# A change to a kernel

A Trainium2 kernel in raw Bass. Each change is traced through the code before it is run; then its result is given, and at the end why.

## The inputs

From the reference program:

~~~python
kernel_name = 'mk_xattn_seq_d4_seqx_r4_f4b385'
~~~

The reference program's inputs, by name, type and shape:

~~~text
x: float32 [8, 112, 256]
ctx_768: float32 [8, 375, 192]
mask_BxS_bf0: bool [8, 112]
mask_BxS2_bf0: bool [8, 375]
L0_xattn_Wq1: float32 [256, 1024]
L0_xattn_Wk1: float32 [256, 1024]
L0_xattn_Wv1: float32 [256, 1024]
L0_xattn_Wo1: float32 [1024, 256]
L0_xattn_bo1: float32 [256]
L0_xattn_Wq2: float32 [256, 1024]
L0_xattn_Wk2: float32 [192, 1024]
L0_xattn_Wv2: float32 [192, 1024]
L0_xattn_Wo2: float32 [1024, 256]
L0_xattn_bo2: float32 [256]
L0_xattn_Wp: float32 [256, 2048]
L0_xattn_bp: float32 [2048]
L0_xattn_Wf: float32 [1024, 256]
L0_xattn_bf: float32 [256]
L0_xattn_g1: float32 [256]
L0_xattn_b1: float32 [256]
L0_xattn_g2: float32 [256]
L0_xattn_b2: float32 [256]
L0_xattn_g3: float32 [256]
L0_xattn_b3: float32 [256]
L1_xattn_wq1: float32 [256, 1024]
L1_xattn_wk1: float32 [256, 1024]
L1_xattn_wv1: float32 [256, 1024]
L1_xattn_wo1: float32 [1024, 256]
L1_xattn_bo1: float32 [256]
L1_xattn_wq2: float32 [256, 1024]
L1_xattn_wk2: float32 [192, 1024]
L1_xattn_wv2: float32 [192, 1024]
L1_xattn_wo2: float32 [1024, 256]
L1_xattn_bo2: float32 [256]
L1_xattn_w_ff1: float32 [256, 2048]
L1_xattn_b_ff1: float32 [2048]
L1_xattn_w_ff2: float32 [1024, 256]
L1_xattn_b_ff2: float32 [256]
L1_xattn_ln1_g: float32 [256]
L1_xattn_ln1_b: float32 [256]
L1_xattn_ln2_g: float32 [256]
L1_xattn_ln2_b: float32 [256]
L1_xattn_ln3_g: float32 [256]
L1_xattn_ln3_b: float32 [256]
L2_xattn_Wq: float32 [256, 1024]
L2_xattn_Wk: float32 [192, 1024]
L2_xattn_Wv: float32 [192, 1024]
L2_xattn_Wo: float32 [1024, 256]
L2_xattn_bo: float32 [256]
L2_xattn_gamma: float32 [256]
L2_xattn_beta: float32 [256]
L3_xattn_ln1_w: float32 [256]
L3_xattn_ln1_b: float32 [256]
L3_xattn_qkv_w: float32 [256, 768]
L3_xattn_qkv_b: float32 [768]
L3_xattn_proj_w: float32 [256, 256]
L3_xattn_proj_b: float32 [256]
L3_xattn_ln2_w: float32 [256]
L3_xattn_ln2_b: float32 [256]
L3_xattn_q_w: float32 [256, 256]
L3_xattn_q_b: float32 [256]
L3_xattn_k_w: float32 [192, 256]
L3_xattn_k_b: float32 [256]
L3_xattn_v_w: float32 [192, 256]
L3_xattn_v_b: float32 [256]
L3_xattn_out_w: float32 [256, 256]
L3_xattn_out_b: float32 [256]
L3_xattn_ln3_w: float32 [256]
L3_xattn_ln3_b: float32 [256]
L3_xattn_mlp1_w: float32 [256, 1024]
L3_xattn_mlp1_b: float32 [1024]
L3_xattn_mlp2_w: float32 [1024, 256]
L3_xattn_mlp2_b: float32 [256]
~~~

## The kernel

This version passes the check below. Parts that the changes do not touch are left out, as marked.

~~~python
from collections import namedtuple
from contextlib import ExitStack
import numpy as np
import concourse.bass as bass
from concourse import mybir
B, T, C = 8, 112, 256
S2, E = 375, 192
SP = S2 + 1
KM = S2 // 3
H = 16
PAIR = 2 * T
NPAIR = B // 2
CHUNK = 4 * T
EPS = 1e-5
MASKED = -1e38
NP_, WQ = 4, 512
# ... lines 17 to 19 left out
        follow=0.5, v_first=0.4, ahead=7.9, ahead_direct=8, before=0.9, open_step=0.2, v_head=1.9,
# ... lines 21 to 24 left out
        sp=dict(w=-1),
# ... lines 26 to 28 left out
        follow=0.4, v_first=0.8, ahead=2, ahead_direct=8.5, before=99, open_step=0.7, v_head=3.3,
# ... lines 30 to 33 left out
        sp=dict(w=-1),
# ... lines 35 to 37 left out
        follow=0.4, v_first=0.4, ahead=7, ahead_direct=8.3, before=0.9, open_step=0.3, v_head=1.4,
# ... lines 39 to 42 left out
        sp=dict(w=-1),
# ... lines 44 to 46 left out
        follow=0.4, v_first=0.4, ahead=2, ahead_direct=8, before=99, open_step=0.7, v_head=3.3,
# ... lines 48 to 51 left out
        sp=dict(w=-1),
# ... lines 53 to 56 left out
def make_stages():
    W = 1024
    L0s = dict(i=0, self_=True, small=False, ln=0, res=0, q=(0, 0, W), k=(1, 0, W), v=(2, 0, W), o=(3, 0, C),
               loop_items=((5, 4), (6, 5)), end_items=((4, 0),), qscale=0.125, escale=1.0, nscale=1.0)
    L0c = dict(i=1, self_=False, small=False, ln=1, res=1, q=(0, 0, W), k=(4, 0, W), v=(5, 0, W), o=(1, 0, C),
               loop_items=((8, 2), (9, 3)), end_items=((10, 0),), qscale=0.125, escale=1.0, nscale=1.0)
    L1s = dict(i=2, self_=True, small=False, ln=3, res=3, q=(4, 0, W), k=(5, 0, W), v=(1, 0, W), o=(2, 0, C),
               loop_items=((16, 0), (17, 3)), end_items=((15, 4),), qscale=0.125, escale=1.0, nscale=1.0)
    L1c = dict(i=3, self_=False, small=False, ln=4, res=4, q=(4, 0, W), k=(0, 0, W), v=(3, 0, W), o=(5, 0, C),
               loop_items=((19, 1), (20, 2)), end_items=((21, 4),), qscale=0.125, escale=1.0, nscale=1.0)
# ... lines 67 to 75 stand in the diff
FFS = {
    1: FF(2, 3, 0, 2, 2, 0, "erf", ((11, 4), (12, 5), (13, 1))),
# ... lines 78 to 81 left out
FIRST_CHUNKS = 12
N_LN = 10
Ev = namedtuple("Ev", "kind st a b par batch n seg prev", defaults=(None,) * 7)
def affine(c0, c1=0):
# ... lines 86 to 92 stand in the diff
        self.G = 4 if st.self_ else 1
        self.NU = H // self.G
        self.HPT = 4 if st.small else 2
        self.NT = H // self.HPT
        self.M = 32 if st.small else 64
        self.keys = T if st.self_ else S2
        self.KT = 1 if st.self_ else 3
        self.krows = T if st.self_ else KM
# ... lines 101 to 106 stand in the diff
    base = {"u": [0], "k": [0], "q": [0], "v": [0], "a": [0], "m": [0]}
    for s, sh in zip(stages, shapes):
        base["u"].append(base["u"][-1] + B * sh.NU)
        base["k"].append(base["k"][-1] + sh.NT * (NPAIR if s.self_ else B))
        base["q"].append(base["q"][-1] + sh.NT * NPAIR)
        base["v"].append(base["v"][-1] + sh.NV * B)
        base["a"].append(base["a"][-1] + sh.NO * B)
        base["m"].append(base["m"][-1] + (B if s.small else 0))
    def first_pieces(st):
        sh = shapes[st.i]
# ... lines 117 to 119 left out
        vs = [Ev("v", st, a=hf, b=m, batch=b0) for hf in range(sh.VH) for m in range(sh.KT)]
# ... lines 121 to 123 left out
    def pair_events(st, last):
        sh = shapes[st.i]
        tm = time_of(st)
        out = []
        def put(time, kind, **kw):
            out.append((time, Ev(kind, st, **kw)))
        for par in range(2):
# ... lines 131 to 143 stand in the diff
            put(end + 1 + tm["lnt"], "lnt", a=st.res + 1, par=par, batch=me)
            if st.i == 0:
# ... lines 146 to 178 left out
    def opening(st, direct):
        sh, tm = shapes[st.i], time_of(st)
        qs, ks, vs = first_pieces(st)
# ... lines 182 to 188 left out
                late += [(max(due - tm["before"], .05 + tm["open_step"] * t) + .15 * n, e) for n, e in enumerate(tile)]
        if direct:
            early += vs
        else:
# ... lines 193 to 201 stand in the diff
    def load(st, item, slot):
        return [Ev("w", st, a=item, b=slot, batch=affine(c)) for c in range(4)]
# ... lines 204 to 220 left out
    for st in stages:
# ... lines 222 to 228 left out
        final = pair_events(st, True) + left
        after = stages[st.i + 1] if st.i + 1 < len(stages) else None
# ... lines 231 to 237 stand in the diff
        drain = L + time_of(st)["LA"] + .85
        if bias_next:
            final.append((drain + 5, bias_next))
        if direct:
            final += [(L - .5, src_first)]
            step = time_of(st)["follow"]
            final += in_turn(qk, L + .2, step) + in_turn(v_first, max(drain, L + .2 + step * (len(qk) - 2)), time_of(st)["v_first"])
            segs.append((3, 4, final))
            continue
        ff = FFS[st.i]
# ... lines 248 to 281 left out
        sh = shapes[e.st.i]
        b0, b1 = e.batch or (0, 0)
        if e.kind in ("q", "k", "qk"):
# ... lines 285 to 287 left out
        elif e.kind in ("wo", "ff2", "lnt"):
# ... lines 289 to 296 left out
    for p0, p1, timed in segs:
        events = [e for _, e in sorted(timed, key=lambda x: x[0])]
# ... lines 299 to 305 left out
        before = {k: affine(made[k] - made_here[k] * p0 * looped, made_here[k] * looped) for k in made}
# ... lines 307 to 350 left out
def program(nc, x_in, ctxT, wts, lnp, bo, bff, bsm, lo_rows, mask_s, mask_x, out):
    F32, F32R, I32, U8 = mybir.dt.float32, mybir.dt.float32r, mybir.dt.int32, mybir.dt.uint8
    ACT, ALU, AX = mybir.ActivationFunctionType, mybir.AluOpType, mybir.AxisListType
    stages, shapes, base, segments, item_done = build_schedule()
    with ExitStack() as ctx:
        def sb(name, shape, dt=F32):
            return ctx.enter_context(nc.sbuf_tensor(name, shape, dt))
        def sem(name):
            return ctx.enter_context(nc.semaphore(name))
        x = sb("x", [T, B, C])
# ... lines 361 to 369 stand in the diff
        src = sb("src", [128, 3 * SP], F32R)
        craw = V[:, 2, 0:2 * SP].rearrange("p (k n) -> p k n", k=2)
# ... lines 372 to 375 left out
        mask_words = sb("mask_words", [T, 2, SP // 4], I32)
        maskf = cst[0:T, 0:2, :]
# ... lines 378 to 384 stand in the diff
        ve, rstd, mhalf = sb("ve", [T, 2]), sb("rstd", [T, 2]), sb("mhalf", [T, 1])
        ctx_split = nc.dram_tensor("ctx_split", [B, 128, 3 * SP], F32).ap()
        def bank(name):
            return ctx.enter_context(nc.psum_tensor(name, [128, 512], F32))
        pS = [bank("pS0"), bank("pS1")]
# ... lines 390 to 403 left out
        consts_in = sem("consts_in")
        x_in_sem = sem("x_in_sem")
        bo_in = sem("bo_in")
        craw_in = sem("craw_in")
        ctx_out = sem("ctx_out")
        src_in = sem("src_in")
        mask_in = [sem("mask_in0"), sem("mask_in1")]
        wraw_in = [sem("wraw_in%d" % i) for i in range(4)]
        out_done = sem("out_done")
        const_ready = sem("const_ready")
        ident0 = sem("ident0")
        w_hi, w_lo = sem("w_hi"), sem("w_lo")
        ctx_hi, ctx_lo = sem("ctx_hi"), sem("ctx_lo")
        ctx_lo2 = sem("ctx_lo2")
        pieces = sem("pieces")
        scored = sem("scored")
        maxed = sem("maxed")
        masked, rawmaxed = sem("masked"), sem("rawmaxed")
        exped = sem("exped")
        recip = sem("recip")
        normed = sem("normed")
        transposed = sem("transposed")
# ... lines 426 to 435 stand in the diff
        res_tmp, x_ready = sem("res_tmp"), sem("x_ready")
        ln_stats, ln_mv = sem("ln_stats"), sem("ln_mv")
        ln_ve, ln_rstd = sem("ln_ve"), sem("ln_rstd")
        ln_h = sem("ln_h")
        hT_hi_ready, ln_full, hT_ready = sem("hT_hi_ready"), sem("ln_full"), sem("hT_ready")
        mask_f, mask_ready = sem("mask_f"), sem("mask_ready")
        block = ctx.enter_context(nc.Block())
        def unit(e, p, u=None):
            sh = shapes[e.st.i]
            u = e.a if u is None else u
            return at(affine(base["u"][e.st.i] + e.par * sh.NU + u, 2 * sh.NU), p)
        def unit_ring(e, u=None):
            return (e.a if u is None else u) % 4
        def of_batch(e, p, per):
            return at(affine(per * e.batch[0], per * e.batch[1]), p)
        def k_tiles_before(e, p):
            sh = shapes[e.st.i]
            step = sh.NT if e.st.self_ else 2 * sh.NT
            off = 0 if e.st.self_ else e.par * sh.NT
            return at(affine(base["k"][e.st.i] + off, step), p)
        def wait(eng, s, n):
# ... lines 457 to 469 stand in the diff
            return 512 * parity if e.st.small and not e.st.self_ else 0
        def bank_of(e):
            return e.n[0] % 2
# ... lines 473 to 501 stand in the diff
        def _(sp):
# ... lines 503 to 509 stand in the diff
            def emit(e, p):
# ... lines 511 to 530 stand in the diff
                            sp.dma_start(src[:, h * n:(h + 1) * n].bitcast(F32),
                                         ctx_split[bass.ds(of_batch(e, p, 1), 1), :, h * n:(h + 1) * n]
# ... lines 533 to 549 stand in the diff
                    sp.wait_ge(x_ready, 8 * e.a + e.batch[0] + 1)
                    b = e.batch[0]
                    sp.dma_start(out[:, b, :], x[:, b, :]).then_inc(out_done, 16)
                if e.kind == "bo":
                    sp.wait_ge(x_ready, 8 * (e.a - 1))
                    sp.dma_start(bo_b[:, e.a % 2, :], bo[e.a:e.a + 1, :].broadcast_to([T, C])).then_inc(bo_in, 16)
            walk(sp, emit, "sp")
            sp.wait_ge(out_done, 16 * B)
        @block.tensor
        def _(pe):
            def mm(o, l, r, first, last):
                return nc.tensor.matmul(o, l, r, start=first, stop=last)
            def accumulate(o, passes):
# ... lines 563 to 569 stand in the diff
                    if n != affine(0):
                        wait(pe, done[name], at(n, p))
            seen = set()
            def weights_ready(item):
                if item not in seen:
                    seen.add(item)
                    pe.wait_ge(w_lo, item_done[item])
            pe.wait_ge(const_ready, 1)
            def emit(e, p):
# ... lines 579 to 606 left out
                elif e.kind == "v":
# ... lines 608 to 612 left out
                    if st.self_:
                        a = [[src[:, (hl * 2 + k) * T:(hl * 2 + k + 1) * T] for hl in range(2)] for k in range(2)]
                        passes = []
                        for k in range(2):
                            passes += [(a[k][0], wv[k][0]), (a[k][0], wv[k][1]), (a[k][1], wv[k][0])]
                    else:
# ... lines 619 to 644 stand in the diff
                    wait(pe, pt_ready, U - 1)
                    for i in range(sh.G * sh.KT):
                        lhsT = P[0:T, unit_ring(e), i * sh.krows:(i + 1) * sh.krows]
                        ins = nc.tensor.transpose(pT[e.a % 2][0:sh.krows, i * T:(i + 1) * T], lhsT, ident[0:T, 0:T])
                    ins.then_inc(transposed, 1)
                elif e.kind == "av":
                    U = unit(e, p)
# ... lines 652 to 674 stand in the diff
                    piece_start(e, p)
                    slot, col, ks = st.o
                    passes = []
# ... lines 678 to 688 left out
                elif e.kind in ("ffg", "ffa"):
# ... lines 690 to 699 left out
                    accumulate(pG[bank_of(e)][:, 0:CHUNK], passes).then_inc(pieces, 1)
                elif e.kind == "ff2":
                    ff = FFS[st.i]
                    weights_ready(FF_ITEMS[st.i][2])
# ... lines 704 to 710 stand in the diff
                        hi, lo = w_view(ff.out, 0, t * C, C), w_view(ff.out, 1, t * C, C)
                        passes += [(gh[:, t, a], hi), (gh[:, t, a], lo), (gl[:, t, a], hi)]
                    accumulate(pG[bank_of(e)][0:T, 0:C], passes).then_inc(pieces, 1)
# ... lines 714 to 740 stand in the diff
                g = pG[bank_of(e)] if e.n is not None and e.kind != "w" else None
                if e.kind == "w":
                    buf, view = raw(e)
                    act.wait_ge(wraw_in[buf], at(raw_count(e), p))
# ... lines 745 to 759 stand in the diff
                        wait(act, attended, base["u"][st.i])
                        if st.i == 1:
                            act.wait_ge(ctx_lo2, B)
                            act.wait_ge(ctx_lo, B)
                    else:
                        per = sh.NU // sh.VH
# ... lines 766 to 810 left out
                elif e.kind == "ffg":
# ... lines 812 to 820 left out
                    else:
                        wait(act, hid_lo, N - 1)
                        o = PT[:, N % 2, :]
                        if N % 16 < 2:
                            act.wait_ge(attended, base["u"][st.i + 1])
                    fn = ACT.Gelu if ff.act == "erf" else ACT.Gelu_apprx_tanh
                    act.activation(o, g[:, 0:CHUNK], fn, bias=bff_sb[:, col:col + 1]).then_inc(gelu_ready, 1)
# ... lines 828 to 834 stand in the diff
                col = at(affine(e.batch[0] * WQ, e.batch[1] * WQ), p)
                dve.wait_ge(w_hi, at(e.n, p, 1))
                dve.tensor_tensor(W[:, e.b, 1, bass.ds(col, WQ)], view, W[:, e.b, 0, bass.ds(col, WQ)].bitcast(F32),
                                  ALU.subtract).then_inc(w_lo, 1)
# ... lines 839 to 880 stand in the diff
                dve.wait_ge(bo_in, 16 * (e.a + 1) if e.a else 32)
                wait(dve, x_ready, r)
                dve.tensor_tensor(tmp[0:T, :], ps, bo_b[:, e.a % 2, :], ALU.add).then_inc(res_tmp, 1)
                dve.wait_ge(res_tmp, r + 1)
                dve.tensor_tensor(xb, xb, tmp[0:T, :], ALU.add).then_inc(x_ready, 1)
            def emit(e, p):
                st = e.st
                sh = shapes[st.i]
                isp = e.n is not None and e.kind != "w"
# ... lines 890 to 913 stand in the diff
                            ps = ps.rearrange("p (g n) -> p g n", g=sh.G)
                        dve.tensor_reduce(nmax[:, r, 0:sh.G], ps, AX.X, ALU.max, negate=True).then_inc(maxed, 1)
# ... lines 916 to 924 stand in the diff
                            mk = maskf[:, side(e):side(e) + 1, 0:T].broadcast_to([T, 4, T])
                            dve.tensor_tensor(po, ps.rearrange("p (g n) -> p g n", g=4), mk, ALU.add).then_inc(masked, 1)
# ... lines 927 to 978 left out
                elif e.kind in ("ffg", "ffa"):
# ... lines 980 to 985 left out
                    if ff.value is not None:
                        dve.wait_ge(pieces, at(e.n, p, 1))
                        if e.b == 0 and e.a == 0:
                            dve.wait_ge(attended, base["u"][st.i + 1])
                        col = ff.bias + e.a
# ... lines 991 to 1004 stand in the diff
            pool.memset(ident[:, :], 0.0).then_inc(ident0, 1)
# ... lines 1006 to 1009 left out
                               base=0, pattern=[[-1, T]], channel_multiplier=1).then_inc(ident0, 1)
# ... lines 1011 to 1040 stand in the diff
                        ins = pool.tensor_scalar(o, o, rinv[:, r, i:i + 1], st.nscale, ALU.mult, ALU.mult)
                    ins.then_inc(normed, 1)
                elif e.kind == "ln0":
                    rstd_of(e, p, 0)
                elif e.kind in ("wo", "ff2") and e.a < N_LN - 1:
# ... lines 1046 to 1066 stand in the diff
                        pool.tensor_scalar(mf, mf, 1.0, 1.0, ALU.mult, ALU.mult).then_inc(mask_ready, 1)
            walk(pool, emit, "pool")
# ... lines 1069 to 1125 left out
    lo_rows = (np.arange(128) % 32 >= 16).astype(np.float32).reshape(128, 1)
# ... lines 1127 to 1140 left out
~~~

## The check

Each version is built for the chip and then run in the instruction-level simulator with its race detector on. The run must end, and the outputs must be finite and agree with the reference within bounds. A version can fail by a data race, a semaphore race, a deadlock, NaN or inf, wrong values, a read of memory that it has not written, or a refusal by the build. The simulator fills memory that was never written with NaN and refuses most reads of bytes that still belong to an earlier tile. The race detector takes semaphore waits and drains, with what follows from them, as order. Queue order serves between TensorE's matmuls and transposes, except in the row-tile case below; on another engine it does not order a compute instruction's write after an earlier compute instruction's read, whatever the distance. It also counts as data races, when nothing orders them, two engines on one PSUM bank and 32-partition quadrant, reads included; two matmuls from different row tiles of one tiling mode into one bank and quadrant; and two Pool instructions in which different Q7 cores both read or both write the same 16 partitions, the cores being counted from each operand's start partition. A wait on an engine's compute instruction covers its earlier compute instructions. Most reads of SBUF or PSUM bytes last written under another tensor's name are refused, padding included.

## Change 1, to the kernel above

~~~diff
--- before.py
+++ after.py
@@ -67,9 +67,9 @@
     L2c = dict(i=4, self_=False, small=False, ln=6, res=6, q=(0, 0, W), k=(3, 0, W), v=(5, 0, W), o=(1, 0, C),
                loop_items=((26, 2), (27, 4)), end_items=(), qscale=1.0, escale=1.0, nscale=0.125)
     L3s = dict(i=5, self_=True, small=True, ln=7, res=7, q=(2, 0, W), k=(2, 512, W), v=(4, 0, 512), o=(4, 1024, C),
-               loop_items=((29, 3), (28, 0)), end_items=(), qscale=1.0, escale=0.25, nscale=1.0)
+               loop_items=((29, 3), (28, 0)), end_items=(), qscale=1.0, escale=0.125, nscale=1.0)
     L3c = dict(i=6, self_=False, small=True, ln=8, res=8, q=(0, 0, 512), k=(3, 0, 512), v=(3, 1024, 512),
-               o=(0, 1024, C), loop_items=((30, 5), (31, 1)), end_items=(), qscale=1.0, escale=0.25, nscale=1.0)
+               o=(0, 1024, C), loop_items=((30, 5), (31, 1)), end_items=(), qscale=1.0, escale=0.125, nscale=1.0)
     head = {1: ((7, 1),), 2: ((14, 2),), 3: ((18, 5),), 4: ((25, 1),)}
     return [Stage(head_items=head.get(s["i"], ()), **s) for s in (L0s, L0c, L1s, L1c, L2c, L3s, L3c)]
 FF = namedtuple("FF", "value gate out ln res bias act early")
@@ -86,7 +86,7 @@
     return (c0, c1)
 def at(c, p, plus=0):
     return c[0] + plus + c[1] * p if c[1] else c[0] + plus
-DONE_KINDS = {"q": "q_lo", "qk": "k_lo", "k": "k_lo", "v": "v_ready", "wo": "x_ready", "ff2": "x_ready", "lnt": "hT_ready",
+DONE_KINDS = {"q": "q_ready", "qk": "k_ready", "k": "k_ready", "v": "v_ready", "wo": "x_ready", "ff2": "x_ready", "lnt": "hT_ready",
               "ffg": "gelu_ready", "ffa": "hid_ready"}
 class Shape:
     def __init__(self, st):
@@ -101,6 +101,18 @@
         self.VH = H * self.M // 512
         self.NV = self.VH * self.KT
         self.NO = 1 if st.small else 2
+    def heads(self, u):
+        if self.G == 1:
+            return [(u // self.HPT, u % self.HPT)]
+        if self.HPT == 2:
+            return [(4 * (u // 2) + j, u % 2) for j in range(4)]
+        return [(j, u) for j in range(4)]
+    def last_unit(self, t):
+        if self.G == 1:
+            return (t * self.HPT + self.HPT - 1) | 1
+        return 2 * (t // 4) + 1 if self.HPT == 2 else 3
+    def last_tile(self, u):
+        return max(t for v in (u, u + 1) for t, _ in self.heads(v))
 def build_schedule():
     stages = make_stages()
     shapes = [Shape(s) for s in stages]
@@ -131,13 +143,16 @@
             t0 = par * sh.NU
             me, nxt, nxt_pair = affine(par, 2), affine(par + 1, 2), affine(1, 1)
             for u in range(sh.NU):
-                put(t0 + u, "scores", a=u, par=par, batch=me)
-                put(t0 + u + 1, "norm", a=u, par=par, batch=me)
+                if u % 2 == 0:
+                    put(t0 + u, "duo", a=u, par=par, batch=me)
+                put(t0 + u - .5 * (u % 2), "scores", a=u, par=par, batch=me)
+                put(t0 + u + 1 - .4 * (u % 2), "norm", a=u, par=par, batch=me)
                 put(t0 + u + tm["LT"] + tm["trans"], "trans", a=u, par=par, batch=me)
-                put(t0 + u + tm["LA"] + .8, "av", a=u, par=par, batch=me)
+                if u % 2 == 1:
+                    put(t0 + u + tm["LA"] + .3, "av", a=u, par=par, batch=me)
                 per = sh.NU // sh.NO
                 if u % per == per - 1:
-                    put(t0 + u + tm["LA"] + .85, "ao", a=u // per, par=par, batch=me)
+                    put(t0 + u + tm["LA"] + .4, "ao", a=u // per, par=par, batch=me)
             end = t0 + sh.NU - 1 + tm["LA"]
             put(end + 1 + tm["wo"], "wo", a=st.res, b=st.res < N_LN - 1, par=par, batch=me)
             put(end + 1 + tm["lnh"], "lnh", a=st.res + 1, par=par, batch=me)
@@ -193,9 +208,7 @@
             late += [(tm["v_head"] + tm["v_head_step"] * n, e) for n, e in enumerate(vs)]
         return early, late
     def preparations(st):
-        zero = [Ev("zero", st, batch=affine(0))] if st.small and st.self_ else []
-        mask = [Ev("mask", st, par=0, batch=affine(0))] if st.small else []
-        return zero + mask
+        return [Ev("mask", st, par=0, batch=affine(0))] if st.small else []
     def in_turn(events, t0=0.0, step=1.0):
         return [(t0 + step * i, e) for i, e in enumerate(events)]
     segs = []
@@ -231,7 +244,7 @@
         direct = st.i not in FFS
         follow, opening_late = opening(after, direct) if after else ([], [])
         follow = (preparations(after) if after else []) + follow
-        qk = [e for e in follow if e.kind in ("qk", "q", "k", "zero", "mask")]
+        qk = [e for e in follow if e.kind in ("qk", "q", "k", "mask")]
         v_first = [e for e in follow if e.kind == "v"]
         src_first = Ev("src", after, batch=affine(0)) if after else None
         bias_next = Ev("bo", st, a=st.res + 2, par=0, batch=affine(0)) if st.res + 2 < N_LN else None
@@ -361,9 +374,10 @@
         hT_hi, hT_lo = sb("hT_hi", [128, 2, B * T], F32R), sb("hT_lo", [128, 2, B * T], F32R)
         W = sb("W", [128, 6, 2, 2048], F32R)
         wraw = sb("wraw", [128, 2, WQ])
-        KS = sb("KS", [128, H, SP], F32R)
+        KF = sb("KF", [128, 8, SP])
         V = sb("V", [128, 3, 1024])
-        QH, QL = sb("QH", [128, H, PAIR], F32R), sb("QL", [128, H, PAIR], F32R)
+        QF = sb("QF", [128, 8, PAIR])
+        hid_hi_t, hid_lo_t = sb("hid_hi_t", [128, 8, CHUNK], F32R), sb("hid_lo_t", [128, 8, CHUNK], F32R)
         AOT_hi, AOT_lo = sb("AOT_hi", [128, 8, T], F32R), sb("AOT_lo", [128, 8, T], F32R)
         P = sb("P", [128, NP_, CHUNK])
         PT = sb("PT", [128, 2, CHUNK])
@@ -378,7 +392,6 @@
         causal = sb("causal", [T, T])
         ident = sb("ident", [128, 128])
         lnp_sb, bff_sb, bsm_sb = sb("lnp_sb", [128, N_LN, 2, 2]), sb("bff_sb", [128, 40]), sb("bsm_sb", [128, 6, 4])
-        lo_rows_sb = sb("lo_rows_sb", [128, 1])
         nmax, rawmax = sb("nmax", [T, NP_, 4]), sb("rawmax", [T, 4])
         rsum, rinv = sb("rsum", [T, NP_, 4]), sb("rinv", [T, NP_, 4])
         bn6, mv = sb("bn6", [T, 6]), sb("mv", [T, 2, 2])
@@ -426,10 +439,7 @@
         pt_ready = sem("pt_ready")
         attended = sem("attended")
         ao_hi, ao_lo = sem("ao_hi"), sem("ao_lo")
-        q_zero = sem("q_zero")
-        q_hi, q_lo, q_dup = sem("q_hi"), sem("q_lo"), sem("q_dup")
-        k_hi, k_lo = sem("k_hi"), sem("k_lo")
-        k_all = sem("k_all")
+        q_ready, k_ready = sem("q_ready"), sem("k_ready")
         v_ready = sem("v_ready")
         gelu_ready, hid_ready = sem("gelu_ready"), sem("hid_ready")
         hid_hi, hid_lo = sem("hid_hi"), sem("hid_lo")
@@ -457,13 +467,6 @@
             if type(n) is int and n <= 0:
                 return
             eng.wait_ge(s, n)
-        def wait_apart(eng, s, n):
-            if type(n) is not int:
-                n = eng.to_reg(n)
-            elif n <= 0:
-                return
-            eng.wait_ge(const_ready, 1)
-            eng.wait_ge(s, n)
         def side(e):
             return e.par % 2
         def v_column(e, parity):
@@ -473,29 +476,32 @@
         def walk(eng, emit, name):
             for p0, p1, timed in segments:
                 events = [e for _, e in sorted(timed, key=lambda x: x[0] + TIMES[x[1].st.self_, x[1].st.small][name].get(x[1].kind, 0))]
-                if p1 - p0 > 1:
-                    with eng.Fori(p0, p1) as p:
-                        for e in events:
-                            emit(e, p)
-                else:
+                for p in range(p0, p1):
                     for e in events:
-                        emit(e, p0)
+                        emit(e, p)
         def w_view(slot, hl, col, n):
             return W[:, slot, hl, col:col + n]
-        def hidden(buf):
-            return buf[:, :, :].rearrange("p h n -> p (h n)")[:, 0:8 * CHUNK].rearrange("p (t n) -> p t n", t=8)
-        def k_rewritable(e, p):
-            st = e.st
-            sh = shapes[st.i]
-            if e.batch[1] == 0:
+        def tile_of(e, p):
+            if not e.st.small:
+                return e.a
+            return e.a + 4 * (of_batch(e, p, 1) % 2)
+        def score_tile(e, p, t, of):
+            if not e.st.small:
+                return t
+            b = of_batch(e, p, 1)
+            return t + 4 * ((b // 2 if e.st.self_ or of == "q" else b) % 2)
+        def rewritable(e, p):
+            st, sh = e.st, shapes[e.st.i]
+            n = of_batch(e, p, 1)
+            if e.kind == "k":
+                before = n - 1 if st.small else n
+            else:
+                before = 2 * n - 2 if st.small else 2 * n
+            if before <= 0:
                 return base["u"][st.i]
-            last_unit = (e.a * sh.HPT + sh.HPT - 1) // sh.G
-            if e.kind == "q" or st.self_:
-                return at(affine(base["u"][st.i] + (2 * e.batch[0] - 1) * sh.NU + last_unit + 1, 2 * sh.NU), p)
-            return at(affine(base["u"][st.i] + (e.batch[0] - 1) * sh.NU + last_unit + 1, 2 * sh.NU), p)
-        def ff_before(st):
-            done = [FFS[i].res for i in FFS if i < st.i]
-            return 8 * (max(done) + 1) if done else 0
+            if st.small:
+                return base["u"][st.i] + before * sh.NU
+            return base["u"][st.i] + (before - 1) * sh.NU + sh.last_unit(e.a) + 1
         def gelu_buf(i):
             return P[:, :, :].rearrange("p a n -> p (a n)")[:, i * CHUNK:(i + 1) * CHUNK]
         @block.sync
@@ -503,7 +509,6 @@
             sp.dma_start(lnp_sb[:, :, :, :], lnp).then_inc(consts_in, 16)
             sp.dma_start(bff_sb[:, :], bff).then_inc(consts_in, 16)
             sp.dma_start(bsm_sb[:, :, :], bsm).then_inc(consts_in, 16)
-            sp.dma_start(lo_rows_sb[:, :], lo_rows).then_inc(consts_in, 16)
             sp.dma_start(x[:, :, :], x_in).then_inc(x_in_sem, 16)
             for i in range(2):
                 sp.dma_start(bo_b[:, i, :], bo[i:i + 1, :].broadcast_to([T, C])).then_inc(bo_in, 16)
@@ -511,20 +516,20 @@
                 st = e.st
                 if e.kind == "w":
                     buf, view = raw(e)
-                    wait_apart(sp, w_lo, at(e.n, p, -3 if e.n[0] < FIRST_CHUNKS and not e.n[1] else -1))
+                    wait(sp, w_lo, at(e.n, p, -3 if e.n[0] < FIRST_CHUNKS and not e.n[1] else -1))
                     col = at(affine(e.batch[0] * WQ, e.batch[1] * WQ), p)
                     sp.dma_start(view, wts[e.a, :, bass.ds(col, WQ)]).then_inc(wraw_in[buf], 16)
                 elif e.kind == "src":
-                    wait_apart(sp, v_ready, base["v"][st.i] + of_batch(e, p, shapes[st.i].NV))
+                    wait(sp, v_ready, base["v"][st.i] + of_batch(e, p, shapes[st.i].NV))
                     sh = shapes[st.i]
                     if st.self_:
-                        wait_apart(sp, hT_ready, 8 * st.ln + of_batch(e, p, 1) + 1)
+                        wait(sp, hT_ready, 8 * st.ln + of_batch(e, p, 1) + 1)
                         sv = src[:, 0:4 * T].bitcast(F32).rearrange("p (a k t) -> p a k t", a=2, k=2)
                         tok = of_batch(e, p, T)
                         sp.dma_start(sv[:, 0, :, :], hT_hi[:, :, bass.ds(tok, T)].bitcast(F32)).then_inc(src_in, 16)
                         sp.dma_start(sv[:, 1, :, :], hT_lo[:, :, bass.ds(tok, T)].bitcast(F32)).then_inc(src_in, 16)
                     else:
-                        wait_apart(sp, k_lo, base["k"][st.i] + of_batch(e, p, sh.NT))
+                        wait(sp, k_ready, base["k"][st.i] + of_batch(e, p, sh.NT))
                         sp.wait_ge(ctx_out, 16 * (B - 1) if st.i == 1 and e.batch == affine(0) else 16 * B)
                         n = 3 * SP // 2
                         for h in range(2):
@@ -533,17 +538,17 @@
                                          .rearrange("a p n -> (a p) n")).then_inc(src_in, 16)
                 elif e.kind == "mask":
                     words = shapes[st.i].keys // 4 if st.self_ else SP // 4
-                    wait_apart(sp, maxed, base["u"][st.i] if e.batch[1] == 0 else unit(e, p, -shapes[st.i].NU))
+                    wait(sp, maxed, base["u"][st.i] if e.batch[1] == 0 else unit(e, p, -shapes[st.i].NU))
                     msrc = mask_s if st.self_ else mask_x
                     sp.dma_start(mask_words[:, side(e), 0:words],
                                  msrc[bass.ds(of_batch(e, p, 1), 1), :].broadcast_to([T, words])).then_inc(mask_in[side(e)], 16)
                 elif e.kind == "ctx":
                     b = of_batch(e, p, 1)
-                    wait_apart(sp, ctx_lo, b)
-                    wait_apart(sp, ctx_lo2, b)
+                    wait(sp, ctx_lo, b)
+                    wait(sp, ctx_lo2, b)
                     sp.dma_start(craw[:, :, :], ctxT[:, bass.ds(b, 1), :, :].rearrange("p b k t -> p (b k) t")).then_inc(craw_in, 16)
-                    wait_apart(sp, ctx_lo, b + 1)
-                    wait_apart(sp, ctx_lo2, b + 1)
+                    wait(sp, ctx_lo, b + 1)
+                    wait(sp, ctx_lo2, b + 1)
                     sp.dma_start(ctx_split[bass.ds(b, 1), :, :].rearrange("a p n -> (a p) n"),
                                  cst[:, :, :].rearrange("p a n -> p (a n)")).then_inc(ctx_out, 16)
                 if e.kind == "ff2" and st.i == 6:
@@ -563,7 +568,7 @@
                 for i, (l, r) in enumerate(passes):
                     ins = mm(o, l, r, i == 0, i == len(passes) - 1)
                 return ins
-            done = {"q_lo": q_lo, "k_lo": k_lo, "v_ready": v_ready, "x_ready": x_ready, "hT_ready": hT_ready,
+            done = {"q_ready": q_ready, "k_ready": k_ready, "v_ready": v_ready, "x_ready": x_ready, "hT_ready": hT_ready,
                     "gelu_ready": gelu_ready, "hid_ready": hid_ready}
             def piece_start(e, p):
                 for name, n in e.prev or ():
@@ -619,26 +624,24 @@
                         s = [src[:, i * SP + e.b * KM:i * SP + (e.b + 1) * KM] for i in range(3)]
                         passes = [(s[0], wv[0][0]), (s[0], wv[0][1]), (s[1], wv[0][0]), (s[2], wv[1][0]), (s[2], wv[1][1])]
                     accumulate(pG[bank_of(e)][0:sh.krows, :], passes).then_inc(pieces, 1)
-                elif e.kind == "scores":
+                elif e.kind == "duo":
                     U = unit(e, p)
-                    tile = (e.a * sh.G + sh.G - 1) // sh.HPT
-                    if (e.a * sh.G) % sh.HPT == 0:
-                        wait(pe, q_lo, at(affine(base["q"][st.i] + tile + 1, sh.NT), p))
-                        wait(pe, k_lo, k_tiles_before(e, p) + tile + 1)
-                    wait(pe, exped, U - 1)
-                    for g in range(sh.G):
-                        h = e.a * sh.G + g
-                        t = h // sh.HPT
-                        qc = slice(e.par * T, (e.par + 1) * T)
-                        kc = slice(e.par * T, (e.par + 1) * T) if st.self_ else slice(0, SP)
-                        n = T if st.self_ else SP
-                        o = pS[e.a % 2][0:T, g * T:g * T + n]
-                        if st.small:
-                            passes = [(QH[:, h, qc], KS[:, t, kc]), (QL[:, h, qc], KS[:, t, kc])]
-                        else:
-                            passes = [(QH[:, h, qc], KS[:, h, kc]), (QL[:, h, qc], KS[:, h, kc])]
-                        ins = accumulate(o, passes)
-                    ins.then_inc(scored, 1)
+                    tile = sh.last_tile(e.a)
+                    if not st.self_:
+                        wait(pe, q_ready, at(affine(base["q"][st.i] + tile + 1, sh.NT), p))
+                    wait(pe, k_ready, k_tiles_before(e, p) + tile + 1)
+                    wait(pe, exped, U)
+                    qc = slice(e.par * T, (e.par + 1) * T)
+                    kc = qc if st.self_ else slice(0, SP)
+                    n = T if st.self_ else SP
+                    rows = 128 // sh.HPT
+                    for i in range(sh.G):
+                        for u in range(2):
+                            t, r = sh.heads(e.a + u)[i]
+                            rg = slice(rows * r, rows * (r + 1))
+                            ins = mm(pS[u][0:T, i * T:i * T + n], QF[rg, score_tile(e, p, t, "q"), qc],
+                                     KF[rg, score_tile(e, p, t, "k"), kc], True, True)
+                    ins.then_inc(scored, 2)
                 elif e.kind == "trans":
                     U = unit(e, p)
                     wait(pe, normed, U + 1)
@@ -652,23 +655,22 @@
                     pe.wait_ge(pt_ready, U + 1)
                     per = sh.NU // sh.NO
                     o = e.a // per
-                    if e.a % per == 0:
+                    if (e.a - 1) % per == 0:
                         A = at(affine(base["a"][st.i] + e.par * sh.NO + o, 2 * sh.NO), p)
                         wait(pe, ao_lo, A - 1)
                         pe.wait_ge(v_ready, at(affine(base["v"][st.i] + e.par * sh.NV + (o + 1) * sh.KT * sh.VH // sh.NO, 2 * sh.NV), p))
                     ob = pO[o if sh.NO == 2 else side(e)]
-                    for g in range(sh.G):
-                        h = e.a * sh.G + g
-                        t = (h // sh.HPT) % 4
-                        row = sh.M * (h % sh.HPT)
-                        passes = []
-                        vc = v_column(e, side(e))
+                    vc = v_column(e, side(e))
+                    for i in range(sh.G):
                         for m in range(sh.KT):
                             vs = side(e) if st.self_ else m
-                            pt = PT[0:sh.krows, e.a % 2, (g + m) * T:(g + m + 1) * T]
-                            passes.append((V[0:sh.krows, vs, vc + h * sh.M:vc + (h + 1) * sh.M], pt))
-                        ins = accumulate(ob[row:row + sh.M, t * T:(t + 1) * T], passes)
-                    ins.then_inc(attended, 1)
+                            for u in range(2):
+                                t, r = sh.heads(e.a - 1 + u)[i]
+                                h = t * sh.HPT + r
+                                ins = mm(ob[sh.M * r:sh.M * (r + 1), (t % 4) * T:(t % 4 + 1) * T],
+                                         V[0:sh.krows, vs, vc + h * sh.M:vc + (h + 1) * sh.M],
+                                         PT[0:sh.krows, u, (i + m) * T:(i + m + 1) * T], m == 0, m == sh.KT - 1)
+                    ins.then_inc(attended, 2)
                 elif e.kind == "wo":
                     weights_ready(ITEM_OF[st.i]["o"])
                     pe.wait_ge(ao_lo, at(affine(base["a"][st.i] + (e.par + 1) * sh.NO, 2 * sh.NO), p))
@@ -704,7 +706,7 @@
                     k = sorted(FFS).index(st.i)
                     pe.wait_ge(hid_lo, 16 * k + 8 * (e.batch[0] // 4 + 1))
                     piece_start(e, p)
-                    gh, gl = hidden(KS), hidden(QH)
+                    gh, gl = hid_hi_t, hid_lo_t
                     passes = []
                     for t in range(8):
                         a = slice(e.b * T, (e.b + 1) * T)
@@ -714,27 +716,7 @@
             walk(pe, emit, "pe")
         @block.scalar
         def _(act):
-            act.wait_ge(consts_in, 64)
-            def q_hi_of(st, e, g):
-                if st.small:
-                    act.wait_ge(q_zero, 3)
-                    for i in range(4):
-                        r = slice(32 * i, 32 * i + 32)
-                        ins = act.activation(QH[r, 4 * e.a + i, :], g[r, 0:PAIR], ACT.Identity,
-                                             bias=bsm_sb[r, 0 if st.self_ else 3, e.a:e.a + 1])
-                    ins.then_inc(q_hi, 1)
-                else:
-                    act.activation(QH[0:64, 2 * e.a, :], g[0:64, 0:PAIR], ACT.Copy, scale=st.qscale)
-                    act.activation(QH[64:128, 2 * e.a + 1, :], g[64:128, 0:PAIR], ACT.Copy, scale=st.qscale).then_inc(q_hi, 1)
-                    act.activation(QH[0:64, 2 * e.a + 1, :], g[64:128, 0:PAIR], ACT.Copy, scale=st.qscale).then_inc(q_dup, 1)
-            def k_hi_of(st, e, g):
-                n = PAIR if st.self_ else SP
-                if st.small:
-                    act.activation(KS[:, 4 + e.a, 0:n], g[:, 0:n], ACT.Identity,
-                                   bias=bsm_sb[:, 1 if st.self_ else 4, e.a:e.a + 1]).then_inc(k_all, 1)
-                else:
-                    act.activation(KS[0:64, 2 * e.a, 0:n], g[0:64, 0:n], ACT.Copy)
-                    act.activation(KS[64:128, 2 * e.a + 1, 0:n], g[64:128, 0:n], ACT.Copy).then_inc(k_hi, 1)
+            act.wait_ge(consts_in, 48)
             def emit(e, p):
                 st = e.st
                 sh = shapes[st.i]
@@ -745,15 +727,14 @@
                     wait(act, pieces, at(e.seg, p))
                     col = at(affine(e.batch[0] * WQ, e.batch[1] * WQ), p)
                     act.activation(W[:, e.b, 0, bass.ds(col, WQ)], view, ACT.Copy).then_inc(w_hi, 1)
-                elif e.kind in ("q", "k", "qk"):
+                elif e.kind == "q":
                     act.wait_ge(pieces, at(e.n, p, 1))
-                    wait(act, scored, k_rewritable(e, p))
-                    if e.batch[1] == 0:
-                        wait(act, x_ready, ff_before(st))
-                    if "q" in e.kind:
-                        q_hi_of(st, e, g)
-                    if "k" in e.kind:
-                        k_hi_of(st, e, g[:, PAIR:2 * PAIR] if e.kind == "qk" else g)
+                    wait(act, scored, rewritable(e, p))
+                    o = QF[:, tile_of(e, p), :]
+                    if st.small:
+                        act.activation(o, g[:, 0:PAIR], ACT.Identity, bias=bsm_sb[:, 3, e.a:e.a + 1]).then_inc(q_ready, 1)
+                    else:
+                        act.activation(o, g[:, 0:PAIR], ACT.Copy, scale=st.qscale).then_inc(q_ready, 1)
                 elif e.kind == "v":
                     act.wait_ge(pieces, at(e.n, p, 1))
                     if e.batch[1] == 0:
@@ -828,7 +809,7 @@
             walk(act, emit, "act")
         @block.vector
         def _(dve):
-            dve.wait_ge(consts_in, 64)
+            dve.wait_ge(consts_in, 48)
             dve.wait_ge(const_ready, 1)
             def split_w(e, p):
                 view = raw(e)[1]
@@ -839,42 +820,12 @@
             def layer_norm(e, p, group):
                 n = 8 * group + of_batch(e, p, 1)
                 xb = x[:, bass.ds(of_batch(e, p, 1), 1), :].rearrange("p a n -> p (a n)")
-                wait_apart(dve, ln_mv, n)
+                wait(dve, ln_mv, n)
                 if group:
-                    wait_apart(dve, x_ready, n - 7)
+                    wait(dve, x_ready, n - 7)
                 dve.bn_stats(bn6[:, :], xb).then_inc(ln_stats, 1)
-                wait_apart(dve, ln_stats, n + 1)
+                wait(dve, ln_stats, n + 1)
                 dve.bn_aggr(mv[:, side(e), :], bn6[:, :]).then_inc(ln_mv, 1)
-            def q_lo_of(st, e, p, g):
-                Q = at(affine(base["q"][st.i] + shapes[st.i].NT * e.batch[0] + e.a, shapes[st.i].NT * e.batch[1]), p)
-                dve.wait_ge(q_hi, Q + 1)
-                if st.small:
-                    for i in range(4):
-                        r = slice(32 * i, 32 * i + 32)
-                        ins = dve.scalar_tensor_tensor(QL[r, 4 * e.a + i, :], g[r, 0:PAIR],
-                                                       bsm_sb[r, 0 if st.self_ else 3, e.a:e.a + 1],
-                                                       QH[r, 4 * e.a + i, :].bitcast(F32), ALU.add, ALU.subtract)
-                    ins.then_inc(q_lo, 1)
-                else:
-                    dve.wait_ge(q_dup, Q + 1)
-                    if st.i == 0 and e.batch[1] == 0:
-                        dve.wait_ge(q_zero, 1)
-                    dve.scalar_tensor_tensor(QL[0:64, 2 * e.a, :], g[0:64, 0:PAIR], st.qscale,
-                                             QH[0:64, 2 * e.a, :].bitcast(F32), ALU.mult, ALU.subtract)
-                    dve.scalar_tensor_tensor(QL[64:128, 2 * e.a + 1, :], g[64:128, 0:PAIR], st.qscale,
-                                             QH[64:128, 2 * e.a + 1, :].bitcast(F32), ALU.mult, ALU.subtract)
-                    dve.tensor_copy(QH[64:128, 2 * e.a, :], QH[0:64, 2 * e.a, :].bitcast(F32)).then_inc(q_lo, 1)
-            def k_lo_of(st, e, p, g):
-                n = PAIR if st.self_ else SP
-                K = at(affine(base["k"][st.i] + shapes[st.i].NT * e.batch[0] + e.a, shapes[st.i].NT * e.batch[1]), p)
-                dve.wait_ge(k_hi, K + 1)
-                if st.small:
-                    dve.scalar_tensor_tensor(KS[:, e.a, 0:n], g[:, 0:n], bsm_sb[:, 1 if st.self_ else 4, e.a:e.a + 1],
-                                             KS[:, 8 + e.a, 0:n].bitcast(F32), ALU.add, ALU.subtract).then_inc(k_lo, 1)
-                else:
-                    dve.tensor_tensor(KS[64:128, 2 * e.a, 0:n], g[0:64, 0:n], KS[0:64, 2 * e.a, 0:n].bitcast(F32), ALU.subtract)
-                    dve.tensor_tensor(KS[0:64, 2 * e.a + 1, 0:n], g[64:128, 0:n], KS[64:128, 2 * e.a + 1, 0:n].bitcast(F32),
-                                      ALU.subtract).then_inc(k_lo, 1)
             def residual(e, p, ps):
                 r = 8 * e.a + of_batch(e, p, 1)
                 xb = x[:, bass.ds(of_batch(e, p, 1), 1), :].rearrange("p a n -> p (a n)")
@@ -890,24 +841,33 @@
                 g = pG[bank_of(e)] if isp else None
                 if e.kind == "w":
                     split_w(e, p)
-                elif e.kind == "zero":
-                    dve.wait_ge(scored, base["u"][st.i])
-                    dve.memset(QH[:, :, :].bitcast(F32), 0.0).then_inc(q_zero, 1)
                 elif e.kind == "ln0":
                     if e.batch[0] == 0:
                         dve.wait_ge(x_in_sem, 16)
                     layer_norm(e, p, 0)
-                elif e.kind in ("q", "k", "qk"):
-                    if e.kind == "qk":
-                        dve.wait_ge(k_hi, at(affine(base["k"][st.i] + sh.NT * e.batch[0] + e.a + 1, sh.NT * e.batch[1]), p))
-                    if "q" in e.kind:
-                        q_lo_of(st, e, p, g)
-                    if "k" in e.kind:
-                        k_lo_of(st, e, p, g[:, PAIR:2 * PAIR] if e.kind == "qk" else g)
+                elif e.kind == "k":
+                    dve.wait_ge(pieces, at(e.n, p, 1))
+                    wait(dve, scored, rewritable(e, p))
+                    o = KF[:, tile_of(e, p), 0:SP]
+                    if st.small:
+                        dve.tensor_scalar(o, g[:, 0:SP], bsm_sb[:, 4, e.a:e.a + 1], None, ALU.add).then_inc(k_ready, 1)
+                    else:
+                        dve.tensor_copy(o, g[:, 0:SP]).then_inc(k_ready, 1)
+                elif e.kind == "qk":
+                    dve.wait_ge(pieces, at(e.n, p, 1))
+                    wait(dve, scored, rewritable(e, p))
+                    t = tile_of(e, p)
+                    if st.small:
+                        dve.tensor_scalar(QF[:, t, :], g[:, 0:PAIR], bsm_sb[:, 0, e.a:e.a + 1], None, ALU.add)
+                        dve.tensor_scalar(KF[:, t, 0:PAIR], g[:, PAIR:2 * PAIR], bsm_sb[:, 1, e.a:e.a + 1], None,
+                                          ALU.add).then_inc(k_ready, 1)
+                    else:
+                        dve.tensor_scalar(QF[:, t, :], g[:, 0:PAIR], st.qscale, None, ALU.mult)
+                        dve.tensor_copy(KF[:, t, 0:PAIR], g[:, PAIR:2 * PAIR]).then_inc(k_ready, 1)
                 elif e.kind == "scores":
                     U = unit(e, p)
                     r = unit_ring(e)
-                    (wait_apart if st.small else wait)(dve, scored, U + 1)
+                    wait(dve, scored, U + 1)
                     ps = pS[e.a % 2][0:T, 0:sh.G * sh.keys]
                     if not st.small:
                         if sh.G > 1:
@@ -916,9 +876,9 @@
                     else:
                         i = U - base["u"][5]
                         if e.a == 0:
-                            wait_apart(dve, mask_ready, at(affine(base["m"][st.i] + e.par + 1, 2), p))
-                        wait_apart(dve, transposed, U - NP_ + 1)
-                        wait_apart(dve, maxed, U)
+                            wait(dve, mask_ready, at(affine(base["m"][st.i] + e.par + 1, 2), p))
+                        wait(dve, transposed, U - NP_ + 1)
+                        wait(dve, maxed, U)
                         po = P[0:T, r, 0:sh.G * sh.keys]
                         if st.self_:
                             po = po.rearrange("p (g n) -> p g n", g=4)
@@ -991,14 +951,12 @@
                         dve.scalar_tensor_tensor(PT[:, N % 2, :], g[:, 0:CHUNK], bff_sb[:, col:col + 1], gelu_buf(N % 2),
                                                  ALU.add, ALU.mult).then_inc(hid_ready, 1)
                         dve.wait_ge(hid_ready, N + 1)
-                    if e.b == 0 and e.a == 0:
-                        dve.wait_ge(scored, base["u"][st.i + 1])
-                    if e.b == 1 and e.a == 0:
-                        dve.wait_ge(x_ready, 8 * ff.res + 4)
+                    if e.a == 0:
+                        wait(dve, x_ready, 8 * ff.res + 4 if e.b else 8 * (sorted(f.res for f in FFS.values())[k - 1] + 1) if k else 0)
                     hid = PT[:, N % 2, :]
-                    dve.tensor_copy(hidden(KS)[:, e.a, :], hid).then_inc(hid_hi, 1)
+                    dve.tensor_copy(hid_hi_t[:, e.a, :], hid).then_inc(hid_hi, 1)
                     dve.wait_ge(hid_hi, N + 1)
-                    dve.tensor_tensor(hidden(QH)[:, e.a, :], hid, hidden(KS)[:, e.a, :].bitcast(F32), ALU.subtract).then_inc(hid_lo, 1)
+                    dve.tensor_tensor(hid_lo_t[:, e.a, :], hid, hid_hi_t[:, e.a, :].bitcast(F32), ALU.subtract).then_inc(hid_lo, 1)
             walk(dve, emit, "dve")
         @block.gpsimd
         def _(pool):
@@ -1011,30 +969,20 @@
             pool.affine_select(out=ident[:, :], in_=ident[:, :], compare_op=ALU.not_equal, fill=1.0,
                                base=0, pattern=[[-1, 128]], channel_multiplier=1).then_inc(const_ready, 1)
             pool.wait_ge(ident0, 4)
-            pool.memset(QL[:, :, :].bitcast(F32), 0.0).then_inc(q_zero, 1)
-            pool.wait_ge(consts_in, 64)
+            pool.wait_ge(consts_in, 48)
             def rstd_of(e, p, group):
                 n = 8 * group + of_batch(e, p, 1)
-                wait_apart(pool, ln_mv, n + 1)
+                wait(pool, ln_mv, n + 1)
                 pool.tensor_scalar(ve[:, side(e):side(e) + 1], mv[:, side(e), 1:2], EPS, None, ALU.add).then_inc(ln_ve, 1)
                 pool.wait_ge(ln_ve, n + 1)
                 pool.tensor_tensor(rstd[:, side(e):side(e) + 1], ve[:, side(e):side(e) + 1], mhalf[:, :], ALU.pow).then_inc(ln_rstd, 1)
             def emit(e, p):
                 st = e.st
                 sh = shapes[st.i]
-                if e.kind == "zero":
-                    pool.wait_ge(scored, base["u"][st.i])
-                    pool.memset(QL[:, :, :].bitcast(F32), 0.0).then_inc(q_zero, 1)
-                elif e.kind in ("k", "qk") and st.small:
-                    n = PAIR if st.self_ else SP
-                    K = at(affine(base["k"][st.i] - base["k"][5] + sh.NT * e.batch[0] + e.a, sh.NT * e.batch[1]), p)
-                    wait_apart(pool, k_all, K + 1)
-                    pool.tensor_scalar(KS[:, 8 + e.a, 0:n], KS[:, 4 + e.a, 0:n].bitcast(F32), lo_rows_sb[:, 0:1], 1.0,
-                                       ALU.mult, ALU.mult).then_inc(k_hi, 1)
-                elif e.kind == "norm":
+                if e.kind == "norm":
                     U = unit(e, p)
                     r = unit_ring(e)
-                    wait_apart(pool, recip, U + 1)
+                    wait(pool, recip, U + 1)
                     for i in range(sh.G):
                         n = sh.keys
                         o = P[0:T, r, i * n:(i + 1) * n]
@@ -1046,21 +994,21 @@
                     rstd_of(e, p, e.a + 1)
                 elif e.kind == "ctx":
                     b = of_batch(e, p, 1)
-                    wait_apart(pool, craw_in, 16 * b + 16)
-                    wait_apart(pool, ctx_out, 16 * b)
+                    wait(pool, craw_in, 16 * b + 16)
+                    wait(pool, ctx_out, 16 * b)
                     for i in range(2):
                         ins = pool.tensor_scalar(cst[:, 2 * i, :].bitcast(F32R), craw[:, i, :], 1.0, 1.0, ALU.mult, ALU.mult)
                     ins.then_inc(ctx_hi, 1)
-                    wait_apart(pool, ctx_hi, b + 1)
+                    wait(pool, ctx_hi, b + 1)
                     pool.tensor_tensor(cst[:, 1, :].bitcast(F32R), craw[:, 0, :], cst[:, 0, :], ALU.subtract).then_inc(ctx_lo, 1)
                 elif e.kind == "mask":
                     m = at(affine(base["m"][st.i] + e.batch[0], e.batch[1]), p)
                     keys = sh.keys
-                    wait_apart(pool, mask_in[side(e)], at(affine(8 * base["m"][st.i] + 16 * (e.par // 2 + 1), 16 * (e.batch[1] // 2)), p))
-                    wait_apart(pool, maxed, base["u"][st.i] if e.batch[1] == 0 else unit(e, p, -sh.NU))
+                    wait(pool, mask_in[side(e)], at(affine(8 * base["m"][st.i] + 16 * (e.par // 2 + 1), 16 * (e.batch[1] // 2)), p))
+                    wait(pool, maxed, base["u"][st.i] if e.batch[1] == 0 else unit(e, p, -sh.NU))
                     mf = maskf[:, side(e), 0:keys]
                     ins = pool.tensor_scalar(mf, mask_words[:, side(e), :].bitcast(U8)[:, 0:keys], MASKED, 1.0, ALU.mult, ALU.mult).then_inc(mask_f, 1)
-                    wait_apart(pool, mask_f, m + 1)
+                    wait(pool, mask_f, m + 1)
                     if st.self_:
                         pool.tensor_tensor(mf, mf, causal[:, :], ALU.add).then_inc(mask_ready, 1)
                     else:
~~~

### Trace

**Step 1. Hunks in order.**
- escale in L3s and L3c goes 0.25 to 0.125.
- DONE_KINDS is renamed to `q_ready` and `k_ready`, with `qk` mapped to `k_ready`.
- Shape gains `heads`, `last_unit` and `last_tile`.
- `pair_events` gains "duo", with av on odd units only.
- The "zero" event goes.
- KS, QH, QL and lo_rows_sb are replaced by KF, QF, hid_hi_t and hid_lo_t.
- q_zero, q_hi, q_lo, q_dup, k_hi, k_lo and k_all are replaced by q_ready and k_ready.
- `wait_apart` becomes `wait`, and `Fori` becomes a Python loop.
- `k_rewritable` becomes `rewritable`, with `tile_of` and `score_tile`.
- consts_in threshold goes 64 to 48.
- PE: "duo" does row-tiled fp32 scores into pS0 and pS1; av does two units at once.
- ACT keeps only "q"; DVE takes "k" and "qk"; Pool loses its zero and k work.
- The feed-forward hidden buffers get their own waits.

**Step 2. escale.** In the old small stage, KS rows with index %32 ≥ 16 held the low part and the others the high part, so one 16-wide product was spread over 32 rows. KF now holds full K in all 32 rows. Both halves then contribute the whole product, which is doubled, and 0.125 halves it back. This is consistent.

**Step 3. Space.** Removed: KS 16·376·4 = 24064, QH and QL 2·14336 = 28672, and 4 bytes, giving 52740 per partition. Added: KF 12032, QF 7168, hidden 2·14336 = 28672, giving 47872. The total shrinks.

**Step 4. Row tiles in "duo".** With G=1 and HPT=2, `heads(0)` = (0,0) and `heads(1)` = (0,1): rows 0–63 go to pS[0] and rows 64–127 to pS[1]. With G=4 and HPT=2, every matmul of one unit has r = u%2, so each bank sees one row tile. In the small self stage, units 0 and 2 both use pS[0], from row tiles 0 and 2. Does anything separate them? `wait(pe, exped, U)` with U=2 needs the exponentials of units 0 and 1, which come after `scored`. That orders them. Start rows 0/32/64/96 are legal for the 32 rows of a head in a small stage, as the Trainium skill lists those row tile positions.

**Step 5. av pairing.** Rows `sh.M*r` put the two interleaved groups in different quadrants of one pO bank. The Trainium skill says groups in different quadrants of a bank are independent, so the m-outer, u-inner order with `start` at m==0 keeps both sums. For G=1, e.a=1 begins o=0 (`(e.a - 1) % per == 0`, per=8), and e.a=9 begins o=1 with t=4. For G=4, e.a=1 and 3 give o=0 and 1. `pt_ready, U + 1` at odd U covers both PT halves.

**Step 6. Removed const_ready waits.** `wait_apart` also waited on const_ready. On Pool, could mhalf be read too early? `pool.wait_ge(ident0, 4)` remains before any event; the increments in lines 1006–1009 are not printed. DVE and PE still wait on const_ready themselves. consts_in now has three DMAs, 3·16 = 48, which agrees with the new threshold.

**Step 7. `rewritable`.** Large qk, pair n=1, tile 0, G=4: base + (2−1)·4 + 1 + 1 = base+6, so batch 1's units 0 and 1 have been scored, and these are the last readers of tiles 0–3 of pair 0. Cross k, batch 1, tile 0: base + 0 + 2. Small stages alternate tiles 0–3 and 4–7. Pair 2 waits for before=2 batches, which are the earlier users of the same half, and `score_tile` uses b//2 or b accordingly. The ring is sound.

**Step 8. Who increments what "duo" waits for?** The wait for cross stages is:
`wait(pe, q_ready, at(affine(base["q"][st.i] + tile + 1, sh.NT), p))`.
The base is built by unchanged code, in the loop over all stages: `base["q"].append(base["q"][-1] + sh.NT * NPAIR)`. Self stages count there too.

Stage 0 (L0s) is self with HPT=2, so NT = 16/2 = 8 and NPAIR = 4. Hence base["q"][1] = 32.

Formerly, the self stage's "qk" event ran `q_lo_of`, which ended with `.then_inc(q_lo, 1)`, so q_lo reached 32 after stage 0 and the base agreed with it.

Now the DVE "qk" branch writes QF with no increment, then writes KF with `.then_inc(k_ready, 1)`. The only printed increments of `q_ready` are in ACT's `elif e.kind == "q"`, where the small branch uses bias column 3, the cross column.

Could a self stage emit separate "q" events? The generator lines (117–119 and neighbours) are left out. But the self "duo" waits on k_ready alone, and the old self bias columns 0 and 1 survive only in "qk". The "k" branch copies SP columns with bias 4, which is cross only. So self stages use "qk".

**Step 9. Running it.** Stage 0: q_ready stays 0, and the self units proceed on k_ready, base["k"][0]=0, first wait at `last_tile(0)+1` = 4. Stage 1, p=0, par=0, e.a=0: tile = 0, so the wait is q_ready ≥ 32+0+1 = 33. ACT's "q" events of stage 1 number at most 8·4 = 32 over the whole stage. Even if all ran ahead, 32 < 33. They cannot all run ahead either: pair 1 tile 0 waits `scored` ≥ base u + 16 + 2, which needs that same blocked PE. PE therefore holds at the first duo of stage 1 at the latest, and scored never advances from there. Later cross stages cannot help, as they come after on the same queue.

Does another line lift q_ready? None printed: the diff shows no second `then_inc(q_ready`, and base["q"] is in no hunk.

**Step 10. Remaining places.** hid_hi_t reuse waits on x_ready of the earlier ff2; the name `k` there comes from unprinted lines. In "qk", DVE reads one PSUM input and an SBUF scalar, which is legal. The PE order of av against trans rests on LA and LT, which are not printed; an error there would also be a hang.

**Step 11. Weighing.** No race was found in stage 0. The count of q_ready, 32 short after the first self stage, blocks PE on every schedule. The forecast is that the kernel stops with PE waiting for 33 on q_ready, and the other engines follow.

Verdict before the run: it deadlocks (chance of passing: 4 in 100).

### Result

The version deadlocked.

~~~text
DeadlockException: Deadlock detected!
simulate(): machine quiescent with 52 timeline(s) still parked — deadlock:
  core 0 I-16436: parked on SemWait { wait: SyncWait { sync_type: semaphore, id: 120, ant_name: Some("pieces"), wait_mode: sem_ge_imm, wait_value: Some(72), wait_reg: None }, receive_overhead_ns: 4 }
  core 0 I-193: parked on SemWait { wait: SyncWait { sync_type: semaphore, id: 141, ant_name: Some("x_ready"), wait_mode: sem_ge_imm, wait_value: Some(8), wait_reg: None }, receive_overhead_ns: 0 }
  core 0 I-1977: parked on SemWait { wait: SyncWait { sync_type: semaphore, id: 133, ant_name: Some("q_ready"), wait_mode: sem_ge_imm, wait_value: Some(33), wait_reg: None }, receive_overhead_ns: 29 }
~~~

## Trying a fix

Steps 8 and 9 found this. The last message line is PE, parked on `q_ready` at 33 = 32 + 0 + 1. A repair must leave self stages out of `base["q"]`.

~~~diff
--- before.py
+++ after.py
@@ -121,5 +121,5 @@
         base["u"].append(base["u"][-1] + B * sh.NU)
         base["k"].append(base["k"][-1] + sh.NT * (NPAIR if s.self_ else B))
-        base["q"].append(base["q"][-1] + sh.NT * NPAIR)
+        base["q"].append(base["q"][-1] + (0 if s.self_ else sh.NT * NPAIR))
         base["v"].append(base["v"][-1] + sh.NV * B)
         base["a"].append(base["a"][-1] + sh.NO * B)
~~~

The bases at stages 1, 3, 4 and 6 become 0, 32, 64 and 96, matching the increments made by ACT, so the first cross wait asks for 1. No buffer or instruction is added. The only printed use of `base["q"]` left is in `duo`. The risk is a second fault in the cross, small or feed-forward stages, which the early stop hid; the printed counts there agree. Chance of passing: 85 in 100.

The patched version passed the check.

The run confirms the forecast: with self stages left out of `base["q"]`, the program ends and passes the check, and no second fault showed; the patched version was not run on a chip. The patch cures the fault. It lowers only thresholds that nothing could meet, adds no wait and gives up no part of the change. The try's "must" is too strong: the offset could also be mended in the waits that use it.

## Why change 1 failed

The rule that decides the case comes from the code: a `wait_ge` threshold must count only what increments that semaphore. Before the change, `.then_inc(q_lo, 1)` at the end of `q_lo_of`, run for the self "qk" events too, kept the same base line right. A chip would be expected to hang as well: the Trainium skill's page on debugging hangs lists unsatisfiable semaphore waits as a cause (not run).

The trace in hindsight. Steps 8 and 9 decided it, and their counts hold, as do the space totals.

Step 5 is false in part: "For G=4, e.a=1 and 3 give o=0 and 1" holds only for large stages. The small self stage has NO 1 and per 4, so both give o=0 and only e.a=1 starts the output. Its G=1 sentence, with per=8, likewise holds only for large stages: the small cross stage has NO 1 and per 16, so e.a=9 stays in o=0, with t=2.

Step 9's "base["q"] is in no hunk" is too wide: the "duo" hunk adds a wait that reads it. The line that builds it is in no hunk. Its "no second `then_inc(q_ready`" is false as a count of lines: ACT's "q" branch has two, one for small stages and one for the others. Each event runs only one of them, so the count of increments stands.

Step 8 left the self event kinds to unprinted generator lines; the result bears out its reading. Step 10 left the order of av against trans and the name `k` open on left-out lines; the patched version, which changes neither, settles both for the simulator only. No second fault was named, and none showed.

To carry over. When one semaphore replaces another and some event kinds stop incrementing it, recount every base or offset that feeds its waits, including those in lines the change does not touch.
